# A change to a kernel

A Trainium2 kernel in raw Bass. Each change is traced through the code before it is run; then its result is given, and at the end why.

## The inputs

From the reference program:

~~~python
kernel_name = 'mk_xattn_ffn_d1_seqx_r4_80b238'
~~~

The reference program's inputs, by name, type and shape:

~~~text
x: float32 [4, 512, 512]
ctx_2048: float32 [4, 1024, 512]
mask_BxS2_bk0: bool [4, 1024]
L0_ffn_gate_weight: float32 [64, 512]
L0_ffn_gate_up_proj: float32 [64, 384, 512]
L0_ffn_down_proj: float32 [64, 512, 192]
L0_ffn_similarity: float32 [64, 64]
~~~

## The kernel

This version passes the check below. Parts that the changes do not touch are left out, as marked.

~~~python
from contextlib import ExitStack
import concourse.bass as bass
from concourse import mybir
F32, F32R, F16 = mybir.dt.float32, mybir.dt.float32r, mybir.dt.float16
I32, U32, U8 = mybir.dt.int32, mybir.dt.uint32, mybir.dt.uint8
ACT, ALU, AX = mybir.ActivationFunctionType, mybir.AluOpType, mybir.AxisListType
ds = bass.ds
P = 128
TOP, SEL = 8, 4
THRESH = 0.5
EPS = 1e-5
BIG = 1e30
ROUND = 12582912.0
FAR = 4096.0
def xattn_ffn(nc, x, ctx, ctxT, mask, gateT, w_in, w_out, sim, out):
    T, D = x.shape
    B, M, _ = ctx.shape
    E = gateT.shape[1]
    F2 = w_in.shape[2] // (D // P)
    F = F2 // 2
    FP = w_out.shape[1]
    NT = T // P
    TB = NT // B
    C = D // P
    MT = M // P
    FC = F // FP
    STEPS = T * TOP // P + E
    ROW = D + E
    WI, WO = C * F2, FC * D
    WE = WI + WO
    SCALE = float(D) ** -0.5
# ... lines 32 to 34 left out
    with ExitStack() as stack:
        def sb(name, shape, dt):
            return stack.enter_context(nc.sbuf_tensor(name, shape, dt))
        def ps(name, cols):
            return stack.enter_context(nc.psum_tensor(name, [P, cols], F32))
        def sem(name):
            return stack.enter_context(nc.semaphore(name))
        table = nc.dram_tensor("table", [T, ROW], F32, kind="Internal").ap()
        tt = table.rearrange("(t p) r -> t p r", p=P)
        CONSTS = 9
        x_all = sb("x_all", [P, NT, D], F32)
        raw = sb("raw", [P, 2 * C * M], F32)
        split = sb("split", [P, 4 * C * M], F32R)
# ... lines 48 to 90 left out
        b_r = ps("b_r", 512)
        b_l = ps("b_l", 512)
        const_ready = sem("const_ready")
# ... lines 94 to 142 left out
        K_HI, K_LO, V_HI, V_LO = (split[:, i * C * M:(i + 1) * C * M] for i in range(4))
# ... lines 144 to 152 left out
        S = {n: sem(n) for n in plan_names}
        def chain(eng, name, state={}):
            def step(ins):
                key = id(S[name])
                state[key] = state.get(key, 0) + 1
                ins.then_inc(S[name], 1)
                eng.wait_ge(S[name], state[key])
            return step
# ... lines 161 to 177 left out
        plan = sb("plan", [2, 416], I32)
# ... lines 179 to 191 left out
        idx = sb("idx", [P, STEPS + 8], I32)
        idx_now = sb("idx_now", [P, 4], I32)
        idxf = sb("idxf", [P, STEPS + 8], F32)
        x_flat = x_all[:].rearrange("p t d -> p (t d)")
        xg = [x_flat[:, i * ROW:(i + 1) * ROW] for i in range(2)]
        xT_hi = [pT_hi[:, i * C:(i + 1) * C, :] for i in range(2)]
        xT_lo = [pT_lo[:, i * C:(i + 1) * C, :] for i in range(2)]
        act_g = x_flat[:, 2 * ROW:2 * ROW + F]
        hid = x_flat[:, 2 * ROW + F:2 * ROW + F2]
        hT_hi, hT_lo = qT_hi[:, 0:FC, :], qT_lo[:, 0:FC, :]
        y_sb = [probs[:, i * D:(i + 1) * D] for i in range(2)]
        uniq = x_all[0:E, 0:4, :].rearrange("p a b -> p (a b)")
        scan = x_all[0:E, 4:8, :].rearrange("p a b -> p (a b)")
        ones_w = x_all[0:E, 8:12, :].rearrange("p a b -> p (a b)")
        oh16 = x_all[:, 12:16, :].rearrange("p a b -> p (a b)").bitcast(F16)
        oh_hi = oh16[:, 0:STEPS * TOP].rearrange("p (s k) -> p s k", k=TOP)
        oh_lo = oh16[:, 2048:2048 + P * TOP].rearrange("p (s k) -> p s k", k=TOP)
        y_free = sem("y_free")
        idx_copied = sem("idx_copied")
        gathered = [sem("gathered0"), sem("gathered1")]
        scattered = [sem("scattered0"), sem("scattered1")]
        weights_loaded = sem("weights_loaded")
        weights_hi = sem("weights_hi")
        weights_lo = sem("weights_lo")
# ... lines 216 to 220 left out
        hid_ready = sem("hid_ready")
        h_transposed = sem("h_transposed")
        hT_hi_ready = sem("hT_hi_ready")
        hT_lo_ready = sem("hT_lo_ready")
        down_done = sem("down_done")
        y_ready = sem("y_ready")
        more_at = 400
        def raw_of(par):
            return raw[:, ds(par * WE, WI)], raw[0:FP, ds(par * WE + WI, WO)]
        def split_of(par, part):
            o = par * (2 * WE) + part * WE
            return split[:, ds(o, WI)], split[0:FP, ds(o + WI, WO)]
        def wait_alone(eng, semaphore, value):
            if not isinstance(value, int):
                value = eng.to_reg(value)
            eng.wait_ge(const_ready, CONSTS)
            eng.wait_ge(semaphore, value)
        block = stack.enter_context(nc.Block())
        @block.sync
        def _(sp):
# ... lines 241 to 244 left out
            def load_batch(b, first):
                if not first:
                    wait_alone(sp, k_lo, b)
                    sp.wait_ge(k_loaded, b * 16)
                sp.dma_start(k_raw.rearrange("p (c m) -> p c m", c=C),
                             ctxT[ds(b, 1)].rearrange("a (c p) m -> p (a c) m", p=P)).then_inc(k_loaded, 16)
                if not first:
                    sp.wait_ge(v_lo, b)
                    sp.wait_ge(v_loaded, b * 16)
                sp.dma_start(v_raw.rearrange("p (j d) -> p j d", j=MT),
                             ctx[ds(b, 1)].rearrange("a (j p) d -> p (a j) d", p=P)).then_inc(v_loaded, 16)
            def load_x(t, first):
                if not first:
                    sp.wait_ge(x_loaded, t * 16)
                sp.dma_start(x_all[:, t, :], xt[t]).then_inc(x_loaded, 16)
            def store_tile(t, first):
                ready, stored = t + 1, t * 16
                if not isinstance(t, int):
                    ready, stored = sp.to_reg(ready), sp.to_reg(stored)
                sp.wait_ge(x1_ready, ready)
                if not first:
                    sp.wait_ge(x1_stored, stored)
                sp.dma_start(out[ds(t * P, P), :], x_all[:, t, :]).then_inc(x1_stored, 16)
                sp.wait_ge(xn_ready, t + 1)
                sp.dma_start(table[ds(t * P, P), 0:D], xn[:]).then_inc(xn_stored, 16)
            load_batch(0, True)
            load_x(0, True)
# ... lines 272 to 282 left out
            def load_expert(e):
                i, o = raw_of(e % 2)
                sp.dma_start(i, w_in[ds(e, 1)].rearrange("a p n -> p (a n)")).then_inc(weights_loaded, 16)
                sp.dma_start(o, w_out[ds(e, 1)].rearrange("a p n -> p (a n)")).then_inc(weights_loaded, 16)
            sp.wait_ge(k_lo, B)
            sp.wait_ge(v_lo, B)
            load_expert(0)
            for t in range(NT):
                sp.wait_ge(S["wf_saved"], t + 1)
                if t:
                    sp.wait_ge(S["wf_stored"], 16 * t)
                sp.dma_start(tt[t][:, D:ROW], wf_sb[:, t % 2, :]).then_inc(S["wf_stored"], 16)
            sp.wait_ge(weights_loaded, 32)
            load_expert(1)
            with sp.Fori(1, E // 2) as i:
                for par in range(2):
                    e = 2 * i + par
                    wait_alone(sp, weights_lo, 4 * i + 2 * par - 2 if False else 4 * i + 2 * par - 2)
                    sp.wait_ge(weights_loaded, 32 * (2 * i + par))
                    ri, ro = raw_of(par)
                    sp.dma_start(ri, w_in[ds(e, 1)].rearrange("a p n -> p (a n)")).then_inc(weights_loaded, 16)
                    sp.dma_start(ro, w_out[ds(e, 1)].rearrange("a p n -> p (a n)")).then_inc(weights_loaded, 16)
        @block.gpsimd
        def _(pool):
            g = nc.gpsimd
            g.iota(iota_e[:], pattern=[[1, E]], base=0, channel_multiplier=0, allow_small_or_imprecise_dtypes=True).then_inc(const_ready, 1)
            g.memset(ones[:], 1.0).then_inc(const_ready, 1)
            pool.wait_ge(const_ready, 2)
            g.affine_select(out=ident[:], in_=ones[:], compare_op=ALU.is_equal, fill=0.0, base=0,
                            pattern=[[-1, P]], channel_multiplier=1).then_inc(const_ready, 1)
            g.iota(iota_s[:], pattern=[[1, 200]], base=0, channel_multiplier=0,
                   allow_small_or_imprecise_dtypes=True).then_inc(const_ready, 1)
            g.iota(tok1[:], pattern=[[P, NT]], base=1, channel_multiplier=1,
                   allow_small_or_imprecise_dtypes=True).then_inc(const_ready, 1)
            g.iota(pe_id[:, 0:1], pattern=[[0, 1]], base=0, channel_multiplier=1,
                   allow_small_or_imprecise_dtypes=True).then_inc(const_ready, 1)
            g.affine_select(out=lower[:], in_=ones[0:E, 0:E], compare_op=ALU.is_gt, fill=0.0, base=0,
                            pattern=[[1, E]], channel_multiplier=-1).then_inc(const_ready, 1)
            g.affine_select(out=tri[:], in_=ones[:, 0:TOP * TOP].rearrange("p (a b) -> p a b", a=TOP),
                            compare_op=ALU.is_gt, fill=0.0, base=0,
                            pattern=[[1, TOP], [-1, TOP]], channel_multiplier=0).then_inc(const_ready, 1)
            g.affine_select(out=csel[:], in_=ones[0:E, 0:2], compare_op=ALU.is_ge, fill=0.0, base=E - 1,
                            pattern=[[-1, 2]], channel_multiplier=-1).then_inc(const_ready, 1)
            def gather(s, par):
                g.indirect_dma_start(out=xg[par], out_offset=None, in_=table,
                                     in_offset=bass.IndirectOffsetOnAxis(ap=idx[:, s:s + 1], axis=0),
                                     bounds_check=bound, oob_is_err=False).then_inc(gathered[par], 16)
            g.memset(neg_half[:], -0.5).then_inc(half_ready, 1)
            pool.wait_ge(half_ready, 1)
            for n in range(2 * NT):
                pool.wait_ge(mv_done, n + 1)
                if n:
                    pool.wait_ge(xn_ready if n % 2 == 0 else xq_ready, (n + 1) // 2)
                g.tensor_scalar(var_eps[:], mv[:, 1:2], EPS, None, ALU.add).then_inc(var_done, 1)
                pool.wait_ge(var_done, n + 1)
                g.tensor_tensor(rstd[:], var_eps[:], neg_half[:], ALU.pow).then_inc(rstd_done, 1)
            pool.wait_ge(c12_saved, NT)
            g.iota(iota_hi, pattern=[[1, STEPS], [0, TOP]], base=0, channel_multiplier=0,
                   allow_small_or_imprecise_dtypes=True).then_inc(S["iota_ready"], 1)
            g.iota(iota_lo, pattern=[[1, P], [0, TOP]], base=0, channel_multiplier=0,
                   allow_small_or_imprecise_dtypes=True).then_inc(S["iota_ready"], 1)
            bound = pool.to_reg(T - 1)
            pool.wait_ge(S["idx_ready"], 1)
            pool.wait_ge(S["wf_stored"], 16 * NT)
            pool.wait_ge(xn_stored, 16 * NT)
            pool.wait_ge(x1_stored, 16 * NT)
            gather(0, 0)
            gather(1, 1)
            def pair(i, first):
                for par in range(2):
                    s = 2 * i + par
                    g.tensor_copy(idx_now[:, par:par + 1], idx[:, ds(s + 2, 1)]).then_inc(idx_copied, 1)
                    wait_alone(pool, idx_copied, 4 * i + 2 * par + 1)
                    wait_alone(pool, hid_ready, s + 1)
                    g.indirect_dma_start(out=xg[par], out_offset=None, in_=table,
                                         in_offset=bass.IndirectOffsetOnAxis(ap=idx_now[:, par:par + 1], axis=0),
                                         bounds_check=bound, oob_is_err=False).then_inc(gathered[par], 16)
                    if not first or par:
                        wait_alone(pool, scattered[0], 16 * i + 16 * par)
                    if not first:
                        wait_alone(pool, scattered[1], 16 * i)
                    g.sem_inc(y_free, 1)
                    g.tensor_copy(idx_now[:, 2 + par:3 + par], idx[:, ds(s, 1)]).then_inc(idx_copied, 1)
                    wait_alone(pool, idx_copied, 4 * i + 2 * par + 2)
                    wait_alone(pool, y_ready, s + 1)
                    g.indirect_dma_start(out=out, out_offset=bass.IndirectOffsetOnAxis(ap=idx_now[:, 2 + par:3 + par], axis=0),
                                         in_=y_sb[par], in_offset=None, bounds_check=bound, oob_is_err=False,
                                         compute_op=ALU.add).then_inc(scattered[par], 16)
            pool.wait_ge(S["plan_saved"], 3)
            g.sem_inc(y_free, 1)
            pair(0, True)
            more = pool.value_load(plan[0:1, more_at:more_at + 1], min_val=1, max_val=STEPS // 2 - 1)
            with pool.Fori(1, more + 1) as i:
                pair(i, False)
            for par in range(2):
                pool.wait_ge(scattered[par], 16 * more + 16)
                pool.wait_ge(gathered[par], 16 * more + 32)
        @block.scalar
        def _(act):
            a = nc.scalar
            def split_batch(b, first):
                act.wait_ge(k_loaded, 16 * (b + 1))
                if not first:
                    act.wait_ge(scores_done, TB * b)
                a.copy(K_HI, k_raw).then_inc(k_hi, 1)
                act.wait_ge(v_loaded, 16 * (b + 1))
                if not first:
                    act.wait_ge(readout_done, TB * b)
                a.copy(V_HI, v_raw).then_inc(v_hi, 1)
            def front(t, first):
                act.wait_ge(q_transposed, t + 1)
                if not first:
                    act.wait_ge(scores_done, t)
                a.copy(qT_hi[:].rearrange("p c n -> p (c n)"), b_q[:]).then_inc(qT_hi_ready, 1)
            def softmax(t, first):
                act.wait_ge(neg_max_done, t + 1)
                if not first:
                    act.wait_ge(p_transposed, t)
                a.activation(probs[:], scores[:], ACT.Exp, bias=neg_max[:, 0:1], accum_out=row_sum[:, 0:1]).then_inc(probs_ready, 1)
            def back(t, first):
                act.wait_ge(p_transposed, t + 1)
                if not first:
                    act.wait_ge(readout_done, t)
                a.copy(pT_hi[:].rearrange("p c n -> p (c n)"), b_p[:]).then_inc(pT_hi_ready, 1)
            def router(t, first):
                act.wait_ge(xn_transposed, t + 1)
                if not first:
                    act.wait_ge(logits_done, t)
                a.copy(xnT[:].rearrange("p c n -> p (c n)"), b_r[:]).then_inc(xnT_ready, 1)
                act.wait_ge(r_neg_done, t + 1)
                a.activation(r_exp[:], b_l[:, 0:E], ACT.Exp, bias=r_neg[:, 0:1], accum_out=r_sum[:, 0:1]).then_inc(r_exp_done, 1)
                act.wait_ge(probs_ready, 1)
                act.wait_ge(route_transposed, 2 * t + 2)
                a.copy(w12T[:, ds(t * P, P)], b_l[:, 256:384]).then_inc(w12_saved, 1)
            split_batch(0, True)
            for t in range(NT):
# ... lines 419 to 423 left out
                router(t, t == 0)
            for t in range(NT):
                act.wait_ge(S["look_done"], t + 1)
                if t >= 2:
                    act.wait_ge(S["wf_stored"], 16 * (t - 1))
                a.copy(wf_sb[:, t % 2, :], (b_v, b_r)[t % 2][:, P:P + E]).then_inc(S["wf_saved"], 1)
            def split_hi(par, e1, first):
                act.wait_ge(weights_loaded, 32 * e1)
                (ri, ro), (hi_i, hi_o) = raw_of(par), split_of(par, 0)
                a.copy(hi_i, ri).then_inc(weights_hi, 1)
                a.copy(hi_o, ro).then_inc(weights_hi, 1)
            def xT(s, par):
                act.wait_ge(x_transposed, s + 1)
                a.copy(xT_hi[par].rearrange("p c n -> p (c n)"), b_q[:]).then_inc(xT_hi_ready, 1)
            def silu(s):
                act.wait_ge(gate_up_done, s + 1)
                a.activation(act_g, b_r[:, 0:F], ACT.Silu).then_inc(silu_done, 1)
            def hT(s, first):
                act.wait_ge(h_transposed, s + 1)
                a.copy(hT_hi[0:FP].rearrange("p c n -> p (c n)"), b_v[0:FP, 0:FC * P]).then_inc(hT_hi_ready, 1)
            def y(s, par):
                act.wait_ge(down_done, s + 2)
                act.wait_ge(y_free, s + 1)
                a.copy(y_sb[par], b_s[:, 0:D]).then_inc(y_ready, 1)
            def next_expert(s):
                split_it = act.value_load(plan[1:2, ds(200 + s, 1)], min_val=0, max_val=1)
                with act.If(split_it > 0):
                    e = act.value_load(plan[0:1, ds(s, 1)], min_val=0, max_val=E - 1)
                    act.wait_ge(const_ready, CONSTS)
                    act.wait_ge(down_done, s + 1)
                    act.wait_ge(weights_loaded, 32 * e + 64)
                    par = (e + 1) % 2
                    (ri, ro), (hi_i, hi_o) = raw_of(par), split_of(par, 0)
                    a.copy(hi_i, ri).then_inc(weights_hi, 1)
                    a.copy(hi_o, ro).then_inc(weights_hi, 1)
            split_hi(0, 1, True)
            xT(0, 0)
            xT(1, 1)
            silu(0)
            act.wait_ge(S["plan_saved"], 3)
            next_expert(0)
            more = act.value_load(plan[0:1, more_at:more_at + 1], min_val=1, max_val=STEPS // 2 - 1)
            with act.Fori(0, more) as i:
                for par in range(2):
                    s = 2 * i + par + 1
                    xT(s + 1, par)
                    hT(s - 1 if par else 2 * i, False)
                    silu(s)
                    y(2 * i + par, par)
                    next_expert(s)
            hT(2 * more, False)
            silu(2 * more + 1)
            y(2 * more, 0)
            hT(2 * more + 1, False)
            y(2 * more + 1, 1)
        @block.tensor
        def _(pe):
            m = nc.tensor
            def split_product(o, left, right, n):
                last = None
                for j in range(n):
                    for k, (l, r) in enumerate(((0, 0), (0, 1), (1, 0))):
                        last = m.matmul(o, left[l](j), right[r](j), start=(j == 0 and k == 0), stop=(j == n - 1 and k == 2))
                return last
            def transposes(o, src, n):
                for j in range(n):
                    last = m.transpose(o[:, j * P:(j + 1) * P], src[:, j * P:(j + 1) * P], ident[:])
                return last
            def front(t, b, first):
# ... lines 493 to 500 left out
                for n in range(M // 512):
                    last = split_product(b_s[:, n * 512:(n + 1) * 512],
                                         (lambda j: qT_hi[:, j, :], lambda j: qT_lo[:, j, :]),
                                         (lambda j: kh[:, j, n * 512:(n + 1) * 512], lambda j: kl[:, j, n * 512:(n + 1) * 512]), C)
                last.then_inc(scores_done, 1)
            def back(t, b, first):
                pe.wait_ge(probs_ready, t + 1)
                if not first:
                    pe.wait_ge(pT_lo_ready, t)
                transposes(b_p, probs, MT).then_inc(p_transposed, 1)
                pe.wait_ge(v_lo, b + 1)
                pe.wait_ge(pT_lo_ready, t + 1)
                if not first:
                    pe.wait_ge(x1_ready, t)
                split_product(b_v[:, 0:D], (lambda j: pT_hi[:, j, :], lambda j: pT_lo[:, j, :]),
                              (lambda j: vh[:, j, :], lambda j: vl[:, j, :]), MT).then_inc(readout_done, 1)
# ... lines 517 to 548 left out
            pe.wait_ge(S["map_done"], 2)
            m.transpose(b_r[0:E, 0:P], ir[:], ident[:]).then_inc(S["irT_done"], 1)
            for n in range(T // 512):
                o = (b_s, b_p)[n // 2][0:E, (n % 2) * 512:(n % 2 + 1) * 512]
                m.matmul(o, ir16[:], c12T[:, n * 512:(n + 1) * 512], start=True, stop=True).then_inc(S["cf_done"], 1)
            pe.wait_ge(S["total_done"], 1)
            m.matmul(b_q[0:E, 128:129], lower[:], stepsE[:, 0:1], start=True, stop=True)
            m.matmul(b_q[0:1, 132:133], stepsE[:, 0:1], ones[0:E, 0:1], start=True, stop=True).then_inc(S["bases_done"], 1)
            pe.wait_ge(S["plan_done"], 1)
            m.matmul(b_l[0:2, 0:400], csel[:], cmp[:].rearrange("e a s -> e (a s)"), start=True, stop=True).then_inc(S["bsel2_done"], 1)
            pe.wait_ge(S["irT_saved"], 1)
            pe.wait_ge(S["slots_done"], 1)
            for t in range(NT):
# ... lines 562 to 565 left out
                m.matmul(o[:, 0:P], uniq[:, t * P:(t + 1) * P], irT[:], start=True, stop=True)
                m.matmul(o[:, P:P + E], w12T[:, t * P:(t + 1) * P], ir[:], start=True, stop=True).then_inc(S["ff_done"], 1)
            pe.wait_ge(S["plan_saved"], 3)
            for t in range(NT):
                pe.wait_ge(S["lo_ready"], t + 1)
                for k in range(TOP):
                    last = m.matmul(b_l[:, 0:STEPS], oh_lo[:, :, k], oh_hi[:, :, k],
                                    start=(t == 0 and k == 0), stop=(t == NT - 1 and k == TOP - 1))
                last.then_inc(S["list_done"], 1)
            def x_transpose(s, par, nth):
                pe.wait_ge(xT_lo_ready, s) if nth else None
                pe.wait_ge(gathered[par], nth)
                transposes(b_q, xg[par], C).then_inc(x_transposed, 1)
            def gate_up(s, par):
                e = pe.value_load(plan[0:1, ds(s, 1)], min_val=0, max_val=E - 1)
                pe.wait_ge(weights_lo, 2 * e + 2)
                pe.wait_ge(xT_lo_ready, s + 1)
                wh, wl = split_of(e % 2, 0)[0], split_of(e % 2, 1)[0]
                base = (e % 2) * (2 * WE)
                split_product(b_r[:, 0:F2], (lambda j: xT_hi[par][:, j, :], lambda j: xT_lo[par][:, j, :]),
                              (lambda j: split[:, ds(base + j * F2, F2)], lambda j: split[:, ds(base + WE + j * F2, F2)]), C).then_inc(gate_up_done, 1)
            def h_transpose(s):
                pe.wait_ge(hid_ready, s + 1)
                for j in range(FC):
                    last = m.transpose(b_v[0:FP, j * P:(j + 1) * P], hid[:, j * FP:(j + 1) * FP], ident[:])
                last.then_inc(h_transposed, 1)
            def down(s):
                e = pe.value_load(plan[0:1, ds(s, 1)], min_val=0, max_val=E - 1)
                base = (e % 2) * (2 * WE) + WI
                pe.wait_ge(hT_lo_ready, s + 1)
                pe.wait_ge(y_ready, s)
                split_product(b_s[:, 0:D], (lambda j: hT_hi[0:FP, j, :], lambda j: hT_lo[0:FP, j, :]),
                              (lambda j: split[0:FP, ds(base + j * D, D)], lambda j: split[0:FP, ds(base + WE + j * D, D)]), FC).then_inc(down_done, 1)
            pe.sem_inc(down_done, 1)
            pe.wait_ge(S["idx_ready"], 1)
            pe.wait_ge(gathered[0], 16)
            transposes(b_q, xg[0], C).then_inc(x_transposed, 1)
            pe.wait_ge(gathered[1], 16)
            pe.wait_ge(xT_lo_ready, 1)
            transposes(b_q, xg[1], C).then_inc(x_transposed, 1)
            gate_up(0, 0)
            more = pe.value_load(plan[0:1, more_at:more_at + 1], min_val=1, max_val=STEPS // 2 - 1)
            h_transpose(0)
            with pe.Fori(0, more) as i:
                for par in range(2):
                    s = 2 * i + par + 1
                    pe.wait_ge(gathered[par], 16 * i + 32)
                    pe.wait_ge(xT_lo_ready, 2 * i + par + 2)
                    transposes(b_q, xg[par], C).then_inc(x_transposed, 1)
                    gate_up(s, 1 - par)
                    down(2 * i + par)
# ... lines 617 to 622 left out
        def _(dve):
            v = nc.vector
            def layer_norm(src, dst, n, first, ready, dst_free):
                v.bn_stats(stats[:], src).then_inc(stats_done, 1)
                dve.wait_ge(stats_done, n + 1)
                v.bn_aggr(mv[:], stats[:]).then_inc(mv_done, 1)
                dve.wait_ge(mv_done, n + 1)
                for s_, n_ in dst_free:
                    dve.wait_ge(s_, n_)
                dve.wait_ge(rstd_done, n + 1)
                v.tensor_scalar(dst, src, mv[:, 0:1], rstd[:, 0:1], ALU.subtract, ALU.mult).then_inc(ready, 1)
            def split_batch(b, first):
                dve.wait_ge(k_hi, b + 1)
                v.tensor_tensor(K_LO, k_raw, K_HI, ALU.subtract).then_inc(k_lo, 1)
                dve.wait_ge(v_hi, b + 1)
                v.tensor_tensor(V_LO, v_raw, V_HI, ALU.subtract).then_inc(v_lo, 1)
                if first:
                    dve.wait_ge(small_loaded, 32)
                else:
                    dve.wait_ge(biased, TB * b)
                v.tensor_scalar(mask_bias[:], mask_u8[:, ds(b * M, M)], BIG, -BIG, ALU.mult, ALU.add).then_inc(bias_ready, 1)
            def front(t, b, first):
                dve.wait_ge(x_loaded, 16 * (t + 1))
                layer_norm(x_all[:, t, :], xq[:], 2 * t, first, xq_ready, [] if first else [(q_transposed, t)])
                dve.wait_ge(qT_hi_ready, t + 1)
                v.tensor_tensor(qT_lo[:].rearrange("p c n -> p (c n)"), b_q[:], qT_hi[:].rearrange("p c n -> p (c n)"), ALU.subtract).then_inc(qT_lo_ready, 1)
                dve.wait_ge(scores_done, t + 1)
                dve.wait_ge(bias_ready, b + 1)
                if not first:
                    dve.wait_ge(probs_ready, t)
                v.scalar_tensor_tensor(out=scores[:], in0=b_s[:], scalar=SCALE, in1=mask_bias[:], op0=ALU.mult, op1=ALU.add).then_inc(biased, 1)
                dve.wait_ge(biased, t + 1)
                v.tensor_reduce(neg_max[:], scores[:], AX.X, ALU.max, negate=True).then_inc(neg_max_done, 1)
# ... lines 656 to 760 left out
            v.tensor_scalar(plan[0:1, 0:200], b_l[0:1, 0:200], -1.0, None, ALU.add).then_inc(S["plan_saved"], 1)
            v.tensor_copy(plan[:, 200:400], b_l[0:2, 200:400]).then_inc(S["plan_saved"], 1)
            step(v.tensor_scalar(reroute[0:1, 0:1], b_q[0:1, 132:133], 0.5, 0.25, ALU.mult, ALU.add))
            step(v.tensor_scalar(reroute[0:1, 1:2], reroute[0:1, 0:1], ROUND, -ROUND, ALU.add, ALU.add))
            v.tensor_scalar(plan[0:1, more_at:more_at + 1], reroute[0:1, 1:2], -1.0, None, ALU.add).then_inc(S["plan_saved"], 1)
            for t in range(NT):
                dve.wait_ge(S["ff_done"], t + 1)
                ff = (b_v, b_r)[t % 2][:, 0:P].unsqueeze(1).broadcast_to([P, SEL, P])
                v.tensor_tensor(lookm[:].rearrange("p k h e -> p k (h e)"), chosen[:, t].rearrange("p k h e -> p k (h e)"), ff, ALU.mult).then_inc(S["look_done"], 1)
                dve.wait_ge(S["look_done"], t + 1)
                v.tensor_reduce(slots[:, t * TOP:(t + 1) * TOP], lookm[:].rearrange("p k h e -> p (k h) e"), AX.X, ALU.add).then_inc(S["g_ready"], 1)
                dve.wait_ge(S["g_ready"], t + 1)
            s3 = slots[:].rearrange("p (t k) -> p t k", k=TOP)
# ... lines 774 to 782 left out
            for t in range(NT):
                k8 = slice(t * TOP, (t + 1) * TOP)
                if t:
                    dve.wait_ge(S["list_done"], t)
                v.tensor_tensor(oh_hi, iota_hi, hi16[:, k8].unsqueeze(1).broadcast_to([P, STEPS, TOP]), ALU.is_equal).then_inc(S["hi_ready"], 1)
                step(v.tensor_tensor(oh_lo, iota_lo, lo16[:, k8].unsqueeze(1).broadcast_to([P, P, TOP]), ALU.is_equal))
                dve.wait_ge(S["hi_ready"], t + 1)
                v.tensor_scalar(oh_lo, oh_lo, tok1[:, t:t + 1], None, ALU.mult).then_inc(S["lo_ready"], 1)
            step(v.memset(idxf[:], FAR))
            dve.wait_ge(S["list_done"], NT)
            step(v.tensor_scalar(idxf[:, 0:STEPS], b_l[:, 0:STEPS], 0.0, FAR, ALU.is_equal, ALU.mult))
            step(v.tensor_tensor(idxf[:, 0:STEPS], idxf[:, 0:STEPS], b_l[:, 0:STEPS], ALU.add))
            v.tensor_scalar(idx[:], idxf[:], -1.0, None, ALU.add).then_inc(S["idx_ready"], 1)
            def split_lo(par):
                (ri, ro), (hi_i, hi_o), (lo_i, lo_o) = raw_of(par), split_of(par, 0), split_of(par, 1)
                v.tensor_tensor(lo_i, ri, hi_i, ALU.subtract).then_inc(weights_lo, 1)
                v.tensor_tensor(lo_o, ro, hi_o, ALU.subtract).then_inc(weights_lo, 1)
            def xT(s, par):
                dve.wait_ge(xT_hi_ready, s + 1)
                v.tensor_tensor(xT_lo[par].rearrange("p c n -> p (c n)"), b_q[:], xT_hi[par].rearrange("p c n -> p (c n)"), ALU.subtract).then_inc(xT_lo_ready, 1)
            def hidden(s, par):
                e = dve.value_load(plan[0:1, ds(s, 1)], min_val=0, max_val=E - 1)
                dve.wait_ge(silu_done, s + 1)
                v.scalar_tensor_tensor(out=hid, in0=act_g, scalar=xg[par][:, ds(e + D, 1)], in1=b_r[:, F:F2], op0=ALU.mult, op1=ALU.mult).then_inc(hid_ready, 1)
            def hT(s):
                dve.wait_ge(hT_hi_ready, s + 1)
                v.tensor_tensor(hT_lo[0:FP].rearrange("p c n -> p (c n)"), b_v[0:FP, 0:FC * P], hT_hi[0:FP].rearrange("p c n -> p (c n)"), ALU.subtract).then_inc(hT_lo_ready, 1)
            def next_expert(s):
                split_it = dve.value_load(plan[1:2, ds(200 + s, 1)], min_val=0, max_val=1)
                with dve.If(split_it > 0):
                    e = dve.value_load(plan[0:1, ds(s, 1)], min_val=0, max_val=E - 1)
                    dve.wait_ge(weights_hi, 2 * e + 4)
                    split_lo((e + 1) % 2)
            dve.wait_ge(weights_hi, 2)
            split_lo(0)
            xT(0, 0)
            xT(1, 1)
            hidden(0, 0)
            next_expert(0)
            more = dve.value_load(plan[0:1, more_at:more_at + 1], min_val=1, max_val=STEPS // 2 - 1)
            with dve.Fori(0, more) as i:
                for par in range(2):
                    s = 2 * i + par + 1
                    xT(s + 1, par)
                    hT(2 * i + par)
                    hidden(s, 1 - par)
                    next_expert(s)
            hT(2 * more)
            hidden(2 * more + 1, 1)
            hT(2 * more + 1)
_INS = ["x", "ctx", "ctxT", "mask", "gateT", "w_in", "w_out", "sim"]
def kernel(x, ctx_2048, mask_BxS2_bk0, L0_ffn_gate_weight, L0_ffn_gate_up_proj, L0_ffn_down_proj, L0_ffn_similarity):
    import numpy as np
    import concourse.bacc as bacc
    from concourse.bass_utils import run_bass_kernel_spmd
    def con(a):
        return np.ascontiguousarray(a)
    x, ctx = np.asarray(x), np.asarray(ctx_2048)
    up, down = np.asarray(L0_ffn_gate_up_proj), np.asarray(L0_ffn_down_proj)
    E, F2, D = up.shape
    F = down.shape[2]
# ... lines 844 to 854 left out
    args = [nc.dram_tensor(n, arrays[n].shape, mybir.dt.from_np(arrays[n].dtype), kind="ExternalInput").ap() for n in _INS]
    out = nc.dram_tensor("out", list(arrays["x"].shape), F32, kind="ExternalOutput").ap()
# ... lines 857 to 860 left out
~~~

## The check

Each version is built for the chip and then run in the instruction-level simulator with its race detector on. The run must end, and the outputs must be finite and agree with the reference within bounds. A version can fail by a data race, a semaphore race, a deadlock, NaN or inf, wrong values, a read of memory that it has not written, or a refusal by the build. The simulator fills memory that was never written with NaN and refuses most reads of bytes that still belong to an earlier tile.

## Change 1, to the kernel above

~~~diff
--- before.py
+++ after.py
@@ -196,6 +196,7 @@
         xg = [x_flat[:, i * ROW:(i + 1) * ROW] for i in range(2)]
         xT_hi = [pT_hi[:, i * C:(i + 1) * C, :] for i in range(2)]
         xT_lo = [pT_lo[:, i * C:(i + 1) * C, :] for i in range(2)]
+        w_row = [x_flat[:, 2 * ROW + F2 + i * E:2 * ROW + F2 + (i + 1) * E] for i in range(2)]
         act_g = x_flat[:, 2 * ROW:2 * ROW + F]
         hid = x_flat[:, 2 * ROW + F:2 * ROW + F2]
         hT_hi, hT_lo = qT_hi[:, 0:FC, :], qT_lo[:, 0:FC, :]
@@ -206,7 +207,7 @@
         oh16 = x_all[:, 12:16, :].rearrange("p a b -> p (a b)").bitcast(F16)
         oh_hi = oh16[:, 0:STEPS * TOP].rearrange("p (s k) -> p s k", k=TOP)
         oh_lo = oh16[:, 2048:2048 + P * TOP].rearrange("p (s k) -> p s k", k=TOP)
-        y_free = sem("y_free")
+        w_kept = sem("w_kept")
         idx_copied = sem("idx_copied")
         gathered = [sem("gathered0"), sem("gathered1")]
         scattered = [sem("scattered0"), sem("scattered1")]
@@ -227,9 +228,12 @@
         more_at = 400
         def raw_of(par):
             return raw[:, ds(par * WE, WI)], raw[0:FP, ds(par * WE + WI, WO)]
-        def split_of(par, part):
-            o = par * (2 * WE) + part * WE
-            return split[:, ds(o, WI)], split[0:FP, ds(o + WI, WO)]
+        def pieces(buf, part):
+            o = buf * (2 * WE) + part * WE
+            return (split[:, ds(o, WI // 2)], split[:, ds(o + WI // 2, WI // 2)], split[0:FP, ds(o + WI, WO)])
+        def raw_pieces(par):
+            o = par * WE
+            return (raw[:, ds(o, WI // 2)], raw[:, ds(o + WI // 2, WI // 2)], raw[0:FP, ds(o + WI, WO)])
         def wait_alone(eng, semaphore, value):
             if not isinstance(value, int):
                 value = eng.to_reg(value)
@@ -297,7 +301,7 @@
             with sp.Fori(1, E // 2) as i:
                 for par in range(2):
                     e = 2 * i + par
-                    wait_alone(sp, weights_lo, 4 * i + 2 * par - 2 if False else 4 * i + 2 * par - 2)
+                    wait_alone(sp, weights_lo, 6 * i + 3 * par - 3)
                     sp.wait_ge(weights_loaded, 32 * (2 * i + par))
                     ri, ro = raw_of(par)
                     sp.dma_start(ri, w_in[ds(e, 1)].rearrange("a p n -> p (a n)")).then_inc(weights_loaded, 16)
@@ -348,35 +352,45 @@
             pool.wait_ge(x1_stored, 16 * NT)
             gather(0, 0)
             gather(1, 1)
-            def pair(i, first):
+            pool.wait_ge(w_kept, 1)
+            gather(2, 0)
+            def step_of(i, par, peeled, last=False):
+                s = 2 * i + par
+                if not last:
+                    wait_alone(pool, w_kept, s + 2)
+                    g.tensor_copy(idx_now[:, 1 - par:2 - par], idx[:, ds(s + 3, 1)]).then_inc(idx_copied, 1)
+                    wait_alone(pool, idx_copied, 4 * i + 2 * par + 1)
+                    g.indirect_dma_start(out=xg[1 - par], out_offset=None, in_=table,
+                                         in_offset=bass.IndirectOffsetOnAxis(ap=idx_now[:, 1 - par:2 - par], axis=0),
+                                         bounds_check=bound, oob_is_err=False).then_inc(gathered[1 - par], 16)
+                if not peeled:
+                    wait_alone(pool, scattered[par], 16 * i)
+                g.tensor_copy(idx_now[:, 2 + par:3 + par], idx[:, ds(s, 1)]).then_inc(idx_copied, 1)
+                if peeled and par:
+                    pool.wait_ge(scattered[0], 16)
+                if not peeled:
+                    first = pool.value_load(plan[0:1, ds(200 + s, 1)], min_val=0, max_val=1)
+                    with pool.If(first > 0):
+                        wait_alone(pool, scattered[0], 16 * i + 16 * par)
+                        wait_alone(pool, scattered[1], 16 * i)
+                wait_alone(pool, idx_copied, 4 * i + (par + 1 if last else 2 * par + 2))
+                wait_alone(pool, y_ready, s + 1)
+                g.indirect_dma_start(out=out, out_offset=bass.IndirectOffsetOnAxis(ap=idx_now[:, 2 + par:3 + par], axis=0),
+                                     in_=y_sb[par], in_offset=None, bounds_check=bound, oob_is_err=False,
+                                     compute_op=ALU.add).then_inc(scattered[par], 16)
+            pool.wait_ge(S["plan_saved"], 3)
+            step_of(0, 0, True)
+            step_of(0, 1, True)
+            more = pool.value_load(plan[0:1, more_at:more_at + 1], min_val=E // 2 - 1, max_val=STEPS // 2 - 1)
+            with pool.Fori(1, more) as i:
                 for par in range(2):
-                    s = 2 * i + par
-                    g.tensor_copy(idx_now[:, par:par + 1], idx[:, ds(s + 2, 1)]).then_inc(idx_copied, 1)
-                    wait_alone(pool, idx_copied, 4 * i + 2 * par + 1)
-                    wait_alone(pool, hid_ready, s + 1)
-                    g.indirect_dma_start(out=xg[par], out_offset=None, in_=table,
-                                         in_offset=bass.IndirectOffsetOnAxis(ap=idx_now[:, par:par + 1], axis=0),
-                                         bounds_check=bound, oob_is_err=False).then_inc(gathered[par], 16)
-                    if not first or par:
-                        wait_alone(pool, scattered[0], 16 * i + 16 * par)
-                    if not first:
-                        wait_alone(pool, scattered[1], 16 * i)
-                    g.sem_inc(y_free, 1)
-                    g.tensor_copy(idx_now[:, 2 + par:3 + par], idx[:, ds(s, 1)]).then_inc(idx_copied, 1)
-                    wait_alone(pool, idx_copied, 4 * i + 2 * par + 2)
-                    wait_alone(pool, y_ready, s + 1)
-                    g.indirect_dma_start(out=out, out_offset=bass.IndirectOffsetOnAxis(ap=idx_now[:, 2 + par:3 + par], axis=0),
-                                         in_=y_sb[par], in_offset=None, bounds_check=bound, oob_is_err=False,
-                                         compute_op=ALU.add).then_inc(scattered[par], 16)
-            pool.wait_ge(S["plan_saved"], 3)
-            g.sem_inc(y_free, 1)
-            pair(0, True)
-            more = pool.value_load(plan[0:1, more_at:more_at + 1], min_val=1, max_val=STEPS // 2 - 1)
-            with pool.Fori(1, more + 1) as i:
-                pair(i, False)
-            for par in range(2):
-                pool.wait_ge(scattered[par], 16 * more + 16)
-                pool.wait_ge(gathered[par], 16 * more + 32)
+                    step_of(i, par, False)
+            step_of(more, 0, False, last=True)
+            step_of(more, 1, False, last=True)
+            pool.wait_ge(scattered[0], 16 * more + 16)
+            pool.wait_ge(scattered[1], 16 * more + 16)
+            pool.wait_ge(gathered[0], 16 * more + 32)
+            pool.wait_ge(gathered[1], 16 * more + 16)
         @block.scalar
         def _(act):
             a = nc.scalar
@@ -427,55 +441,62 @@
                 if t >= 2:
                     act.wait_ge(S["wf_stored"], 16 * (t - 1))
                 a.copy(wf_sb[:, t % 2, :], (b_v, b_r)[t % 2][:, P:P + E]).then_inc(S["wf_saved"], 1)
-            def split_hi(par, e1, first):
-                act.wait_ge(weights_loaded, 32 * e1)
-                (ri, ro), (hi_i, hi_o) = raw_of(par), split_of(par, 0)
-                a.copy(hi_i, ri).then_inc(weights_hi, 1)
-                a.copy(hi_o, ro).then_inc(weights_hi, 1)
             def xT(s, par):
                 act.wait_ge(x_transposed, s + 1)
                 a.copy(xT_hi[par].rearrange("p c n -> p (c n)"), b_q[:]).then_inc(xT_hi_ready, 1)
             def silu(s):
                 act.wait_ge(gate_up_done, s + 1)
                 a.activation(act_g, b_r[:, 0:F], ACT.Silu).then_inc(silu_done, 1)
-            def hT(s, first):
+            def hT(s):
                 act.wait_ge(h_transposed, s + 1)
                 a.copy(hT_hi[0:FP].rearrange("p c n -> p (c n)"), b_v[0:FP, 0:FC * P]).then_inc(hT_hi_ready, 1)
-            def y(s, par):
-                act.wait_ge(down_done, s + 2)
-                act.wait_ge(y_free, s + 1)
+            def y(s, par, need):
+                act.wait_ge(down_done, s + 3)
+                if need is not None:
+                    act.wait_ge(scattered[par], need)
                 a.copy(y_sb[par], b_s[:, 0:D]).then_inc(y_ready, 1)
-            def next_expert(s):
+            def step_of(s, i, par, need):
                 split_it = act.value_load(plan[1:2, ds(200 + s, 1)], min_val=0, max_val=1)
+                def tile(piece):
+                    hT(s - 1 if isinstance(s, int) else 2 * i + par)
+                    xT(s + 1, par)
+                    piece(0)
+                    silu(s)
+                    piece(1)
+                    y(s - 1 if isinstance(s, int) else 2 * i + par, par, need)
+                    piece(2)
                 with act.If(split_it > 0):
-                    e = act.value_load(plan[0:1, ds(s, 1)], min_val=0, max_val=E - 1)
-                    act.wait_ge(const_ready, CONSTS)
-                    act.wait_ge(down_done, s + 1)
-                    act.wait_ge(weights_loaded, 32 * e + 64)
-                    par = (e + 1) % 2
-                    (ri, ro), (hi_i, hi_o) = raw_of(par), split_of(par, 0)
-                    a.copy(hi_i, ri).then_inc(weights_hi, 1)
-                    a.copy(hi_o, ro).then_inc(weights_hi, 1)
-            split_hi(0, 1, True)
+                    e = act.value_load(plan[0:1, ds(s, 1)], min_val=0, max_val=E - 2)
+                    hi, src = pieces((e + 1) % 3, 0), raw_pieces((e + 1) % 2)
+                    def piece(j):
+                        if j == 0:
+                            wait_alone(act, down_done, s + 1)
+                            wait_alone(act, weights_loaded, 32 * e + 64)
+                        a.copy(hi[j], src[j]).then_inc(weights_hi, 1)
+                    tile(piece)
+                with act.Else():
+                    tile(lambda j: None)
+            act.wait_ge(weights_loaded, 32)
+            for j in range(3):
+                a.copy(pieces(0, 0)[j], raw_pieces(0)[j]).then_inc(weights_hi, 1)
             xT(0, 0)
+            act.wait_ge(S["plan_saved"], 3)
+            act.wait_ge(weights_loaded, 64)
             xT(1, 1)
+            for j in range(3):
+                a.copy(pieces(1, 0)[j], raw_pieces(1)[j]).then_inc(weights_hi, 1)
             silu(0)
-            act.wait_ge(S["plan_saved"], 3)
-            next_expert(0)
-            more = act.value_load(plan[0:1, more_at:more_at + 1], min_val=1, max_val=STEPS // 2 - 1)
-            with act.Fori(0, more) as i:
+            step_of(1, 0, 0, None)
+            step_of(2, 0, 1, None)
+            more = act.value_load(plan[0:1, more_at:more_at + 1], min_val=E // 2 - 1, max_val=STEPS // 2 - 1)
+            with act.Fori(1, more) as i:
                 for par in range(2):
-                    s = 2 * i + par + 1
-                    xT(s + 1, par)
-                    hT(s - 1 if par else 2 * i, False)
-                    silu(s)
-                    y(2 * i + par, par)
-                    next_expert(s)
-            hT(2 * more, False)
+                    step_of(2 * i + par + 1, i, par, 16 * i)
+            hT(2 * more)
             silu(2 * more + 1)
-            y(2 * more, 0)
-            hT(2 * more + 1, False)
-            y(2 * more + 1, 1)
+            y(2 * more, 0, 16 * more)
+            hT(2 * more + 1)
+            y(2 * more + 1, 1, 16 * more)
         @block.tensor
         def _(pe):
             m = nc.tensor
@@ -578,10 +599,9 @@
                 transposes(b_q, xg[par], C).then_inc(x_transposed, 1)
             def gate_up(s, par):
                 e = pe.value_load(plan[0:1, ds(s, 1)], min_val=0, max_val=E - 1)
-                pe.wait_ge(weights_lo, 2 * e + 2)
+                pe.wait_ge(weights_lo, 3 * e + 3)
                 pe.wait_ge(xT_lo_ready, s + 1)
-                wh, wl = split_of(e % 2, 0)[0], split_of(e % 2, 1)[0]
-                base = (e % 2) * (2 * WE)
+                base = (e % 3) * (2 * WE)
                 split_product(b_r[:, 0:F2], (lambda j: xT_hi[par][:, j, :], lambda j: xT_lo[par][:, j, :]),
                               (lambda j: split[:, ds(base + j * F2, F2)], lambda j: split[:, ds(base + WE + j * F2, F2)]), C).then_inc(gate_up_done, 1)
             def h_transpose(s):
@@ -591,12 +611,12 @@
                 last.then_inc(h_transposed, 1)
             def down(s):
                 e = pe.value_load(plan[0:1, ds(s, 1)], min_val=0, max_val=E - 1)
-                base = (e % 2) * (2 * WE) + WI
+                base = (e % 3) * (2 * WE) + WI
                 pe.wait_ge(hT_lo_ready, s + 1)
                 pe.wait_ge(y_ready, s)
                 split_product(b_s[:, 0:D], (lambda j: hT_hi[0:FP, j, :], lambda j: hT_lo[0:FP, j, :]),
                               (lambda j: split[0:FP, ds(base + j * D, D)], lambda j: split[0:FP, ds(base + WE + j * D, D)]), FC).then_inc(down_done, 1)
-            pe.sem_inc(down_done, 1)
+            pe.sem_inc(down_done, 2)
             pe.wait_ge(S["idx_ready"], 1)
             pe.wait_ge(gathered[0], 16)
             transposes(b_q, xg[0], C).then_inc(x_transposed, 1)
@@ -604,7 +624,7 @@
             pe.wait_ge(xT_lo_ready, 1)
             transposes(b_q, xg[1], C).then_inc(x_transposed, 1)
             gate_up(0, 0)
-            more = pe.value_load(plan[0:1, more_at:more_at + 1], min_val=1, max_val=STEPS // 2 - 1)
+            more = pe.value_load(plan[0:1, more_at:more_at + 1], min_val=E // 2 - 1, max_val=STEPS // 2 - 1)
             h_transpose(0)
             with pe.Fori(0, more) as i:
                 for par in range(2):
@@ -793,40 +813,49 @@
             step(v.tensor_scalar(idxf[:, 0:STEPS], b_l[:, 0:STEPS], 0.0, FAR, ALU.is_equal, ALU.mult))
             step(v.tensor_tensor(idxf[:, 0:STEPS], idxf[:, 0:STEPS], b_l[:, 0:STEPS], ALU.add))
             v.tensor_scalar(idx[:], idxf[:], -1.0, None, ALU.add).then_inc(S["idx_ready"], 1)
-            def split_lo(par):
-                (ri, ro), (hi_i, hi_o), (lo_i, lo_o) = raw_of(par), split_of(par, 0), split_of(par, 1)
-                v.tensor_tensor(lo_i, ri, hi_i, ALU.subtract).then_inc(weights_lo, 1)
-                v.tensor_tensor(lo_o, ro, hi_o, ALU.subtract).then_inc(weights_lo, 1)
             def xT(s, par):
                 dve.wait_ge(xT_hi_ready, s + 1)
                 v.tensor_tensor(xT_lo[par].rearrange("p c n -> p (c n)"), b_q[:], xT_hi[par].rearrange("p c n -> p (c n)"), ALU.subtract).then_inc(xT_lo_ready, 1)
+                v.tensor_copy(w_row[par], xg[par][:, D:ROW]).then_inc(w_kept, 1)
             def hidden(s, par):
                 e = dve.value_load(plan[0:1, ds(s, 1)], min_val=0, max_val=E - 1)
+                dve.wait_ge(w_kept, s + 1)
                 dve.wait_ge(silu_done, s + 1)
-                v.scalar_tensor_tensor(out=hid, in0=act_g, scalar=xg[par][:, ds(e + D, 1)], in1=b_r[:, F:F2], op0=ALU.mult, op1=ALU.mult).then_inc(hid_ready, 1)
+                v.scalar_tensor_tensor(out=hid, in0=act_g, scalar=w_row[par][:, ds(e, 1)], in1=b_r[:, F:F2], op0=ALU.mult, op1=ALU.mult).then_inc(hid_ready, 1)
             def hT(s):
                 dve.wait_ge(hT_hi_ready, s + 1)
                 v.tensor_tensor(hT_lo[0:FP].rearrange("p c n -> p (c n)"), b_v[0:FP, 0:FC * P], hT_hi[0:FP].rearrange("p c n -> p (c n)"), ALU.subtract).then_inc(hT_lo_ready, 1)
-            def next_expert(s):
+            def step_of(s, i, par):
                 split_it = dve.value_load(plan[1:2, ds(200 + s, 1)], min_val=0, max_val=1)
+                def tile(piece):
+                    hT(2 * i + par)
+                    xT(s + 1, par)
+                    piece(0)
+                    hidden(s, 1 - par)
+                    piece(1)
+                    piece(2)
                 with dve.If(split_it > 0):
-                    e = dve.value_load(plan[0:1, ds(s, 1)], min_val=0, max_val=E - 1)
-                    dve.wait_ge(weights_hi, 2 * e + 4)
-                    split_lo((e + 1) % 2)
-            dve.wait_ge(weights_hi, 2)
-            split_lo(0)
+                    e = dve.value_load(plan[0:1, ds(s, 1)], min_val=0, max_val=E - 2)
+                    lo, hi, src = pieces((e + 1) % 3, 1), pieces((e + 1) % 3, 0), raw_pieces((e + 1) % 2)
+                    def piece(j):
+                        wait_alone(dve, weights_hi, 3 * e + 4 + j)
+                        v.tensor_tensor(lo[j], src[j], hi[j], ALU.subtract).then_inc(weights_lo, 1)
+                    tile(piece)
+                with dve.Else():
+                    tile(lambda j: None)
+            for j in range(3):
+                dve.wait_ge(weights_hi, j + 1)
+                v.tensor_tensor(pieces(0, 1)[j], raw_pieces(0)[j], pieces(0, 0)[j], ALU.subtract).then_inc(weights_lo, 1)
             xT(0, 0)
             xT(1, 1)
+            for j in range(3):
+                dve.wait_ge(weights_hi, j + 4)
+                v.tensor_tensor(pieces(1, 1)[j], raw_pieces(1)[j], pieces(1, 0)[j], ALU.subtract).then_inc(weights_lo, 1)
             hidden(0, 0)
-            next_expert(0)
-            more = dve.value_load(plan[0:1, more_at:more_at + 1], min_val=1, max_val=STEPS // 2 - 1)
+            more = dve.value_load(plan[0:1, more_at:more_at + 1], min_val=E // 2 - 1, max_val=STEPS // 2 - 1)
             with dve.Fori(0, more) as i:
                 for par in range(2):
-                    s = 2 * i + par + 1
-                    xT(s + 1, par)
-                    hT(2 * i + par)
-                    hidden(s, 1 - par)
-                    next_expert(s)
+                    step_of(2 * i + par + 1, i, par)
             hT(2 * more)
             hidden(2 * more + 1, 1)
             hT(2 * more + 1)
~~~

### Trace

1. The hunks, in the diff's order.
- `w_row` is new: two [P, E] rows in `x_flat` after `hid`.
- `y_free` goes and `w_kept` comes.
- `split_of` becomes `pieces`/`raw_pieces`: three pieces per expert and three buffers in `split`.
- SP: the `weights_lo` threshold becomes `6 * i + 3 * par - 3`.
- Pool: `pair` becomes `step_of`. It gathers three steps ahead behind `w_kept`, scatters from step 2 on are fully serialised only if `plan[0, 200+s]` is set, and the last two steps are peeled.
- ACT: hT comes before xT, pieces are interleaved, and `y` waits on `scattered`.
- PE: `e % 3`, `3 * e + 3`, `sem_inc(down_done, 2)`.
- DVE: the `w_row` copy, and pieces under If/Else.

2. Shapes. `b_q` filled by C transposes gives D=512, C=4. `uniq` is 2048 wide, so T=2048, NT=16. `b_s` and `b_p` each hold two 512-column halves, so M appears to be 1024. `split` then has 16384 columns and `raw` 8192. Three buffers need 6*WE ≤ 16384, so WE ≤ 2730. FP is `w_out.shape[1]`, and the reshape that gives `w_out` its shape is in left-out lines. F=192, FP=96 would give WE=2560 and 15360 columns, which fits; F=256, FP=128 would give 18432, which does not. The repeated `[0:FP]` slices suggest FP below 128. This total cannot be formed from the printed lines and stays a residual risk.

3. Do the `w_row` bytes collide? They start at `2*ROW+F2`. With E=64 and F2=384 that is 1536 to 1664, inside tiles 0 to 3, where `uniq` lived. DVE waited on every `ff_done`, so the `uniq` reads are finished. The `x1` stores of those tiles are behind Pool's `x1_stored` wait before gather 0, which precedes the first `xT`. Closed.

4. `w_row` reuse. `xT(s+1, par)` overwrites the row that `hidden(s-1)` read. In DVE's step s, `hT(s-1)` runs first. Its `hT_hi_ready` follows `h_transposed`, which follows `hid_ready` s, so that read is complete. The read after write is covered by `dve.wait_ge(w_kept, s + 1)`, which counts copies 0..s.

5. Gathers. Step s refills `xg[1-par]` with step s+3 after `w_kept >= s+2`, meaning step s+1 was transposed and its row copied. `hidden` no longer reads `xg`, so dropping the `hid_ready` wait is sound. Pool puts steps 0, 2, ..., 2more+2 on `gathered[0]`: more+2 of them, 16more+32. Odd steps end at 2more+1: 16more+16. Both final waits match. PE in trip i waits `16 * i + 32` for step 2i+par+2, number i+2 of its parity. One gather per semaphore is in flight at a time.

6. `idx_copied`. Each full step adds two; step s begins at 2s = 4i+2par and waits for +1 and +2. The last two begin at 4more and wait 4more+1 and 4more+2. `idx_now[1-par]` is rewritten only after the previous gather using it landed, through `w_kept`. `idx_now[2+par]` sits behind `scattered[par] >= 16*i`. Column s+3 reaches at most 192 of STEPS+8.

7. Scatters. Were removed waits needed? The Trainium skill's DMA page says an accumulate racing another access to the same bytes can lose a write. What is `plan[0, 200+s]`? `csel` column 0 takes all e, column 1 takes e ≤ E-2. Row 1 is the existing "first step of an expert" flag without the last expert; row 0 appears to be the same flag with it. At a first step Pool waits `scattered[0] >= 16i+16par` and `scattered[1] >= 16i`, which are all earlier scatters. Inside one expert a token seems to occupy one slot, so two steps in flight write distinct rows of `out`; padding indices are out of bounds and dropped. Step 1 waits for step 0 explicitly. Slot uniqueness rests on left-out planning lines. How the race detector treats indirect destinations is not stated; if it takes the whole tensor, steps s-1 and s of one expert would be flagged.

8. `y_sb`. ACT's `y` for step 2i+par waits `scattered[par] >= 16*i`, exactly the earlier scatters from that half. The first two need none. The tail waits 16more for both. `down_done` starts at 2, so `s + 3` means down(s).

9. Weight counts. DVE puts three increments per expert. Loading expert e=2i+par needs expert e-2 split: 3(e-1) = 6i+3par-3. Expert 2 waits 3, expert 3 waits 6. `gate_up` needs 3e+3. DVE's piece j of expert e+1 waits `3 * e + 4 + j`, after 3e+3 earlier increments. ACT waits `32 * e + 64` loads. All agree.

10. Buffer (e+1)%3 last held expert e-2. At the first step s of e, ACT waits `down_done >= s+1`, that is down(s-2). Expert e-1 has at least step s-1, so e-2 ended by s-2. At s=1 the value 2 comes from `sem_inc`, and buffer 2 has no earlier expert. The last expert never triggers a split, so `max_val=E - 2` holds. Step 0's trigger is replaced by the prologue split of expert 1, which follows `plan_saved` and `xT(1, 1)`, hence `idx_ready`.

11. The hT/xT swap on ACT. `hT(s-1)` rewrites `hT_hi`, which down(s-2) read. ACT's previous step ended with `y(s-2)`, which waited `down_done`. `silu(s)` still follows hT(s-1), so `act_g` was consumed.

12. Is there a cycle? At step s: PE needs gather s+1 (Pool step s-2), xT_lo of s (DVE step s-1) and weights of e split at an earlier step. ACT order is hT(s-1), xT(s+1), piece 0, silu(s), piece 1, y(s-1), piece 2. DVE's piece 2 waits for ACT after y(s-1), which needs down(s-1); that needs hT_lo of s-1, already issued by DVE at the start of step s. y also needs scatter s-3, which depends on earlier y. PE's loop tail (h_transpose) is left out; its call before the loop implies the same order. No cycle is found. Loop trips agree: ACT runs steps 1, 2, then i=1..more-1; DVE runs i=0..more-1, both ending at s=2more.

13. Weighing. Counters, reuse and order all close. The riskiest new access is the scatter running beside its predecessor in one expert, covered by `with pool.If(first > 0)` and disjoint rows. Residual risks are detector treatment of `out`, the room for three buffers, and `% 3` on a register. The forecast is a pass.

Verdict before the run: it passes the check (chance of passing: 70 in 100).

### Result

The version passed the check.

## Why change 1 passed

A near version deadlocked:

~~~text
DeadlockException: Deadlock detected!
simulate(): machine quiescent with 5 timeline(s) still parked — deadlock:
  The program has branches, so an instruction said to be still to come may never run.
  Core 0: PL is stuck at I-5551 (FusedRegOps, just before kernel.py:360): w_kept (Sem183) is 160 and must be >= 161. Everything found on this core that adds to it has run; DVE I-5448 (TensorCopy, kernel.py:816) is the last in program order.
  Core 0: DVE is stuck at I-5518 (EventSemaphore, just after kernel.py:824): barrier_Pool_Activation_PE_DVE_SP_release (Sem97) is 0 and must be >= 1. PL I-5523 (EventSemaphore) would add 4, but comes 30 instructions after I-5551, where PL is stuck.
[cut]
~~~

From that version to this one (the hunks that bear on the fault; 3 others are left out):

~~~diff
--- before.py
+++ after.py
@@ -355,12 +355,13 @@
             pool.wait_ge(w_kept, 1)
             gather(2, 0)
-            def step_of(i, par, peeled):
+            def step_of(i, par, peeled, last=False):
                 s = 2 * i + par
-                wait_alone(pool, w_kept, s + 2)
-                g.tensor_copy(idx_now[:, 1 - par:2 - par], idx[:, ds(s + 3, 1)]).then_inc(idx_copied, 1)
-                wait_alone(pool, idx_copied, 4 * i + 2 * par + 1)
-                g.indirect_dma_start(out=xg[1 - par], out_offset=None, in_=table,
-                                     in_offset=bass.IndirectOffsetOnAxis(ap=idx_now[:, 1 - par:2 - par], axis=0),
-                                     bounds_check=bound, oob_is_err=False).then_inc(gathered[1 - par], 16)
+                if not last:
+                    wait_alone(pool, w_kept, s + 2)
+                    g.tensor_copy(idx_now[:, 1 - par:2 - par], idx[:, ds(s + 3, 1)]).then_inc(idx_copied, 1)
+                    wait_alone(pool, idx_copied, 4 * i + 2 * par + 1)
+                    g.indirect_dma_start(out=xg[1 - par], out_offset=None, in_=table,
+                                         in_offset=bass.IndirectOffsetOnAxis(ap=idx_now[:, 1 - par:2 - par], axis=0),
+                                         bounds_check=bound, oob_is_err=False).then_inc(gathered[1 - par], 16)
                 if not peeled:
                     wait_alone(pool, scattered[par], 16 * i)
@@ -373,5 +374,5 @@
                         wait_alone(pool, scattered[0], 16 * i + 16 * par)
                         wait_alone(pool, scattered[1], 16 * i)
-                wait_alone(pool, idx_copied, 4 * i + 2 * par + 2)
+                wait_alone(pool, idx_copied, 4 * i + (par + 1 if last else 2 * par + 2))
                 wait_alone(pool, y_ready, s + 1)
                 g.indirect_dma_start(out=out, out_offset=bass.IndirectOffsetOnAxis(ap=idx_now[:, 2 + par:3 + par], axis=0),
@@ -381,12 +382,14 @@
             step_of(0, 0, True)
             step_of(0, 1, True)
-            more = pool.value_load(plan[0:1, more_at:more_at + 1], min_val=1, max_val=STEPS // 2 - 1)
-            with pool.Fori(1, more + 1) as i:
+            more = pool.value_load(plan[0:1, more_at:more_at + 1], min_val=E // 2 - 1, max_val=STEPS // 2 - 1)
+            with pool.Fori(1, more) as i:
                 for par in range(2):
                     step_of(i, par, False)
+            step_of(more, 0, False, last=True)
+            step_of(more, 1, False, last=True)
             pool.wait_ge(scattered[0], 16 * more + 16)
             pool.wait_ge(scattered[1], 16 * more + 16)
             pool.wait_ge(gathered[0], 16 * more + 32)
-            pool.wait_ge(gathered[1], 16 * more + 48)
+            pool.wait_ge(gathered[1], 16 * more + 16)
         @block.scalar
         def _(act):
~~~

The place easiest to break is the tail of Pool's three-ahead gather. DVE copies a row into `w_row` for steps 0 to 2more+1, so `w_kept` ends at 2more+2. Pool step s waits `w_kept, s + 2`, so a gathering step 2more+1 would ask for 2more+3, which nothing ever adds.

The near version ran `pool.Fori(1, more + 1)` with the wait in every step. Its message says `w_kept` "is 160 and must be >= 161", with the DVE TensorCopy last in program order. That gives 2more+2 = 160, more = 79, and the stuck step 159, the very last. DVE had already reached its closing barrier.

Here `if not last:` skips wait, index copy and gather in the two peeled steps, and `pool.Fori(1, more)` stops at s = 2more-1, which asks for 2more+1. The counts that follow were fitted: `par + 1 if last` for `idx_copied`, and `gathered[1]` at 16 * more + 16 for odd steps 1 to 2more+1. The near version's 16 * more + 48 on `gathered[1]` was also out of reach: even with every step gathering, odd steps 1 to 2more+3 give only 16more+32 (not run).

The deciding rule, that a wait needs as many increments as it asks for, comes from code and message.

On a chip. No chip run of this version is shown, and a pass in the simulator leaves that open.

The trace in hindsight. The forecast was right. Steps 5, 6 and 12 decided it: gather totals more+2 and more+1, `idx_copied` tail values 4more+1 and 4more+2, and matching trip counts. The gap is that no step set the `w_kept` total, 2more+2, against Pool's largest wait, 2more+1; step 5 only says what the wait means, and step 13 named the scatter as riskiest instead. Steps 2 (room for three buffers) and 7 (slot uniqueness, row 0 of the flag) rested on left-out lines, and step 12 on a left-out loop tail. The pass settles these for the check: the build had room, accepted `% 3`, and the detector did not flag neighbouring scatters into `out`.

To carry over. When a prefetch is moved further ahead and gated on a consumer's semaphore, compare the gate's value in the last trips with the total the consumer ever adds, and recount every closing wait on the prefetch semaphores.
